# A change to a kernel

A Trainium2 kernel in Tile for eight cores. Each change is traced through the code before it is run; then its result is given, and at the end why.

## The inputs

From the reference program:

~~~python
kernel_name = 'mk_metaformer_d1_conv_nhwc256_r4_6ef7ac'
~~~

The reference program's inputs, by name, type and shape, before any split over the cores:

~~~text
x: bfloat16 [4, 48, 48, 64]
L0_conv_W_qkv: bfloat16 [64, 192]
L0_conv_b_qkv: bfloat16 [192]
L0_conv_W_proj: bfloat16 [64, 64]
L0_conv_b_proj: bfloat16 [64]
L0_ffn_router_w: bfloat16 [8, 64]
L0_ffn_w1: bfloat16 [8, 682, 64]
L0_ffn_w2: bfloat16 [8, 64, 682]
L0_ffn_w3: bfloat16 [8, 682, 64]
~~~

## The kernel

This version passes the check below.

~~~python
import numpy as np
import ml_dtypes
import concourse.bass as bass
from concourse import mybir
F32 = mybir.dt.float32
BF = mybir.dt.bfloat16
F16 = mybir.dt.float16
U16 = mybir.dt.uint16
U32 = mybir.dt.uint32
ALU = mybir.AluOpType
ACT = mybir.ActivationFunctionType
AX = mybir.AxisListType
CAP = 168
HT = 114
NE = 8
CH = (2, 0, 1)
SCALE = 8 ** -0.5
def input_shard_spec():
    return {"x": (("core_a", "core_b"), None, None, None)}
def _consts():
    p = np.arange(128)
    inv = 1.0 / 10000.0 ** (np.arange(2) / 2.0)
    n = np.arange(64)
    d = p % 8
    pos = np.where(d[:, None] < 4, (n // 8)[None, :], (n % 8)[None, :])
    ang = pos * inv[d % 2][:, None]
    f = np.zeros((128, 0), np.float32)
    cols = {}
    def add(store, name, a):
        cols[name] = (store["w"], a.shape[1])
        store["a"].append(a)
        store["w"] += a.shape[1]
    fs = {"a": [], "w": 0}
    add(fs, "cos", np.cos(ang).astype(np.float32))
    add(fs, "sin", np.sin(ang).astype(np.float32))
    h = (p % 64) // 8
    add(fs, "hmask", (h[:, None] == np.arange(8)[None, :]).astype(np.float32))
    add(fs, "eoff", np.tile(CAP * np.arange(1, 9, dtype=np.float32)[None, :], (128, 1)))
    add(fs, "io8", np.tile(1.0 * np.arange(8, dtype=np.float32)[None, :], (128, 1)))
    add(fs, "qmask", (p[:, None] // 16 == np.arange(8)[None, :]).astype(np.float32))
    add(fs, "mhalf", np.full((128, 4), -0.5, np.float32))
    add(fs, "identf", np.eye(128, dtype=np.float32)[:, 0:9])
    bs = {"a": [], "w": 0}
    add(bs, "ident", np.eye(128))
    add(bs, "tri", 1.0 * (p[:, None] < p[None, :]))
    add(bs, "eofb", np.tile(CAP * np.arange(8)[None, :], (128, 1)))
    reg = np.where(n // 8 < 4, 0, np.where(n // 8 < 6, 1, 2))
    oh = (np.arange(3)[:, None] == reg[None, :]) * 1.0
    r1 = np.zeros((8, 128))
    r1[:3] = np.tile(oh, (1, 2))
    r2 = np.zeros((8, 512))
    r2[:3] = np.tile(-1e30 * (1 - oh), (1, 8))
    ss = {"a": [], "w": 0}
    add(ss, "noh", -np.kron(np.eye(8), np.ones((1, 64))))
    add(ss, "reg1", r1)
    add(ss, "reg2", r2)
    sa = np.concatenate(ss["a"], 1).astype(ml_dtypes.bfloat16)
    fa = np.concatenate(fs["a"], 1).astype(np.float32)
    ba = np.concatenate(bs["a"], 1).astype(ml_dtypes.bfloat16)
    io = (p[:, None] % 16 == p[None, :] % 16).astype(np.float16)
    return fa, ba, sa, io, cols
def kernel(tc, ins, outs):
    nc = tc.nc
    out = outs[0]
    fa, ba, sa, io, cols = _consts()
    sa_d = nc.inline_tensor(sa, "const_small")
    fa_d = nc.inline_tensor(fa, "const_f32")
    ba_d = nc.inline_tensor(ba, "const_bf16")
    io_d = nc.inline_tensor(io, "const_f16")
    import contextlib
    with contextlib.ExitStack() as es:
        cst = es.enter_context(tc.sbuf_pool(name="cst", bufs=1))
        wk = es.enter_context(tc.sbuf_pool(name="wk", bufs=1))
        ps = es.enter_context(tc.psum_pool(name="ps", bufs=1))
        V, A, G, T = nc.vector, nc.scalar, nc.gpsimd, nc.tensor
        SL = NE * CAP
        x = ins["x"]
        pid = nc.sync.partition_id()
        hh = pid % 2
        xf = x[0].rearrange("h w c -> (h w) c").rearrange("(t a p) c -> a p t c", a=2, p=128)
        xa = cst.tile([128, 9, 64], BF, name="xa")
        nc.sync.dma_start(out=xa[:, 6:9, :], in_=xf[bass.ds(hh, 1), :, 6:9, :].squeeze(0))
        nc.sync.dma_start(out=xa[:, 0:6, :], in_=xf[bass.ds(hh, 1), :, 0:6, :].squeeze(0))
        ba_s = cst.tile([128, ba.shape[1]], BF, name="ba_s")
        A.dma_start(out=ba_s[:], in_=ba_d[:, :])
        fa_s = cst.tile([128, fa.shape[1]], F32, name="fa_s")
        A.dma_start(out=fa_s[:], in_=fa_d[:, :])
        sa_s = cst.tile([128, sa.shape[1]], BF, name="sa_s")
        V.memset(sa_s[:], 0.0)
        A.dma_start(out=sa_s[0:8, :], in_=sa_d[:, :])
        ones = cst.tile([128, 384], BF, name="ones")
        V.memset(ones[:], 1.0)
        mxa = cst.tile([128, 3, 128], BF, name="mxa")
        V.memset(mxa[:], 0.0)
        def cf(name):
            o, w = cols[name]
            return fa_s[:, o:o + w]
        def cb(name):
            o, w = cols[name]
            return ba_s[:, o:o + w]
        def cs(name, r):
            o, w = cols[name]
            return sa_s[0:r, o:o + w]
        wqkv = cst.tile([65, 192], BF, name="wqkv")
        G.dma_start(out=wqkv[0:64, :], in_=ins["L0_conv_W_qkv"][:, :])
        G.dma_start(out=wqkv[64:65, :], in_=ins["L0_conv_b_qkv"][:].unsqueeze(0))
        wp = cst.tile([65, 64], BF, name="wp")
        G.dma_start(out=wp[0:64, :], in_=ins["L0_conv_W_proj"][:, :])
        G.dma_start(out=wp[64:65, :], in_=ins["L0_conv_b_proj"][:].unsqueeze(0))
        rw = cst.tile([8, 64], BF, name="rw")
        G.dma_start(out=rw[:], in_=ins["L0_ffn_router_w"][:, :])
        io_s = cst.tile([128, 128], F16, name="io_s")
        G.dma_start(out=io_s[:], in_=io_d[:, :])
        xr2 = x[0].rearrange("(r a) w c -> a r (w c)", a=2)
        xres = cst.tile([128, 3, 3, 64], BF, name="xres")
        for i in CH:
            r0 = 8 * i + 2
            segs = [(0, 8, r0)] if i < 2 else [(0, 6, r0), (6, 8, 0)]
            for (a, b, r) in segs:
                nc.sync.dma_start(
                    out=xres[16 * a:16 * b, i].rearrange("p s c -> p (s c)"),
                    in_=xr2[bass.ds(hh, 1), r:r + b - a, :].squeeze(0).rearrange("r (k d) -> r k d", k=16))
        wT, wtail = [], []
        WO = 16
        for t_, nm in enumerate(("L0_ffn_w1", "L0_ffn_w3")):
            t = cst.tile([128, 1, WO + 2736], BF, name=f"T{nm}")
            u = cst.tile([128, 1, 16], BF, name=f"U{nm}")
            flat = ins[nm][:, :, :].rearrange("e h c -> (e h c)")
            wf = flat[0:2728 * 128].rearrange("(r k) -> r k", k=128) if t_ == 0 else flat[64:64 + 2727 * 128].rearrange("(r k) -> r k", k=128)
            last = 2728 - t_
            V.memset(t[:, 0, WO + 2727:], 0.0)
            nc.sync.dma_start_transpose(out=t[:, :, WO:WO + 2720], in_=wf[0:2720, :])
            nc.sync.dma_start_transpose(out=u[:], in_=wf[last - 16:last, :])
            wT.append(t)
            wtail.append(u)
        fl3 = ins["L0_ffn_w3"][:, :, :].rearrange("e h c -> (e h c)")
        edge = cst.tile([128, 1], BF, name="edge")
        G.dma_start(out=edge[64:128, :], in_=fl3[0:64].unsqueeze(1))
        G.dma_start(out=edge[0:64, :], in_=fl3[5455 * 64:5456 * 64].unsqueeze(1))
        w2n = cst.tile([128, 4, 684], BF, name="w2n")
        V.memset(w2n[:, :, 682:684], 0.0)
        nc.sync.dma_start(out=w2n[:, :, 0:682], in_=ins["L0_ffn_w2"][:, :, :].rearrange("e c h -> (e c) h").rearrange("(g p) h -> p g h", p=128))
        w2T = cst.tile([HT, 6, NE, 2, 64], BF, name="w2T")
        zz = cst.tile([96, SL // 96 * 128], BF, name="zz")
        xd, xg = [], []
        for c in range(3):
            t = tc.dram_tile([SL, 128], BF, name=f"xd{c}")
            xd.append(t)
            xg.append(cst.tile([128, 1, SL], BF, name=f"xg{c}"))
        def zero_xd():
            with tc.issue_after(rs_i[-1].ins):
                G.memset(zz[:], 0.0)
            for t in xd:
                nc.sync.dma_start(out=t[:, :].rearrange("(p a) c -> p (a c)", p=96), in_=zz[:])
        def prep_w(g):
            for hf in range(2):
                tp = ps.tile([HT, 3, 128], BF, name="w2tp", tag="m0")
                for k in range(3):
                    o = 2 * HT * k + hf
                    T.transpose(tp[:, k, :], w2n[:, g, o:o + 2 * HT - 1:2], cb("ident"))
                A.copy(w2T[:, 3 * hf:3 * hf + 3, 2 * g:2 * g + 2, 0], tp[:].rearrange("p q (e c) -> p q e c", e=2))
                V.tensor_copy(w2T[:, 3 * hf:3 * hf + 3, 2 * g:2 * g + 2, 1], w2T[:, 3 * hf:3 * hf + 3, 2 * g:2 * g + 2, 0])
        wr = cst.tile([65, 128], BF, name="wr")
        wv4 = wqkv[:, 0:128].rearrange("p (a b c) -> p a b c", b=2, c=2)
        wr4 = wr[:, :].rearrange("p (a b c) -> p a b c", b=2, c=2)
        V.tensor_scalar(wr4[:, :, 0, :], wv4[:, :, 1, :], -1.0, None, ALU.mult)
        V.tensor_copy(wr4[:, :, 1, :], wv4[:, :, 0, :])
        rwx = cst.tile([9, 64], F32, name="rwx")
        rsum = cst.tile([8, 1], F32, name="rsum")
        rwT = cst.tile([64, 9], F32, name="rwT")
        rhi = cst.tile([65, 9], BF, name="rhi")
        rlo = cst.tile([65, 9], BF, name="rlo")
        wpT = cst.tile([64, 65], F32, name="wpT")
        m2f = cst.tile([65, 9], F32, name="m2f")
        mhi = cst.tile([65, 9], BF, name="mhi")
        mlo = cst.tile([65, 9], BF, name="mlo")
        def prep_router():
            V.memset(rwx[:], -1.0 / 64.0)
            V.tensor_reduce(rsum[:], rw[:], AX.X, ALU.add)
            V.tensor_scalar(rsum[:], rsum[:], -1.0 / 64.0, None, ALU.mult)
            V.tensor_scalar(rwx[0:8, :], rw[:], rsum[:], None, ALU.add)
            rt_ps = ps.tile([64, 9], F32, name="rt_ps", tag="w0")
            T.transpose(rt_ps[:], rwx[:], cf("identf")[0:9, 0:9])
            V.tensor_copy(rwT[:], rt_ps[:])
            V.tensor_copy(rhi[0:64], rwT[:])
            V.tensor_tensor(rlo[0:64], rwT[:], rhi[0:64], ALU.subtract)
            V.memset(rhi[64:65], 0.0)
            V.memset(rlo[64:65], 0.0)
            wpt_ps = ps.tile([64, 66], BF, name="wpt_ps", tag="w0")
            T.transpose(wpt_ps[:, 0:65], wp[:], cb("ident")[0:65, 0:65])
            V.tensor_copy(wpT[:], wpt_ps[:, 0:65])
            m2_ps = ps.tile([65, 9], F32, name="m2_ps", tag="w0")
            T.matmul(m2_ps[:], lhsT=wpT[:], rhs=rwT[:], start=True, stop=True)
            V.tensor_copy(m2f[:], m2_ps[:])
            V.tensor_copy(mhi[:], m2f[:])
            V.tensor_tensor(mlo[:], m2f[:], mhi[:], ALU.subtract)
        xnT, V2, QKbd, atw = [], [], [], []
        for c in range(3):
            t = cst.tile([65, 384], BF, name=f"xnT{c}")
            A.copy(t[64:65, :], ones[64:65, :])
            xnT.append(t)
            t = cst.tile([128, 3, 128], BF, name=f"QKbd{c}")
            V.memset(t[0:64, :, 64:128], 0.0)
            V.memset(t[64:128, :, 0:64], 0.0)
            QKbd.append(t)
        for c in range(3):
            t = cst.tile([128, 3, 2, 4, 2, 9], BF, name=f"V2{c}")
            V.memset(t[:], 0.0)
            V.memset(t[0:64, :, :, :, 0, 8:9], 1.0)
            V.memset(t[64:128, :, :, :, 1, 8:9], 1.0)
            V2.append(t)
            t = cst.tile([65, 384], BF, name=f"atw{c}")
            A.copy(t[64:65, :], ones[64:65, :])
            atw.append(t)
        xrTs = []
        for c in range(3):
            t = cst.tile([65, 384], BF, name=f"xrT{c}")
            A.activation(t[64:65, :], ones[64:65, :], ACT.Copy, scale=0.0)
            xrTs.append(t)
        yT = cst.tile([128, 3, NE, CAP], BF, name="yT")
        x2a = cst.tile([128, 3, 3, 64], F32, name="x2a")
        gat = cst.tile([128, 3, 2, 3], F32, name="gat")
        grw = cst.tile([128, 3, 2, 3], F32, name="grw")
        Ma = cst.tile([128, 3, 3, 8], BF, name="Ma")
        oha = cst.tile([128, 3, 2, 3, 8], F32, name="oha")
        xnda = cst.tile([128, 3, 3, 2, 64], BF, name="xnda")
        wid = cst.tile([128, 3, 24], U16, name="wid")
        mhalf = cf("mhalf")
        last_exp = []
        mt_i = []
        pe_last = []
        rs_i = []
        cnt = [0]
        def rsqrt(ci, dst, ssq, eps):
            v = wk.tile([128, 3], F32, name=f"rsv{ci}")
            V.tensor_scalar(v[:], ssq, 1.0 / 64.0, eps, ALU.mult, ALU.add)
            with tc.high_priority():
                rs_i.append(G.tensor_tensor(dst, v[:], mhalf[:, 0:3], ALU.pow))
        def chunk(ci):
            i = CH[ci]
            nt = lambda shape, dt, name: wk.tile(shape, dt, name=f"{name}{ci}")
            pt = lambda shape, dt, name, tag: ps.tile(shape, dt, name=name, tag=f"{tag}{ci}")
            xt = xa[:, 3 * i:3 * i + 3, :]
            s = nt([128, 3], F32, "ln_s")
            V.tensor_reduce(s[:], xt, AX.X, ALU.add)
            xc = nt([128, 3, 64], F32, "ln_xc")
            V.scalar_tensor_tensor(xc[:], s[:].unsqueeze(2).to_broadcast([128, 3, 64]), -1.0 / 64.0, xt, ALU.mult, ALU.add)
            sq = nt([128, 3, 64], F32, "ln_sq")
            V.tensor_tensor(sq[:], xc[:], xc[:], ALU.mult)
            ssq = nt([128, 3], F32, "ln_ssq")
            V.tensor_reduce(ssq[:], sq[:], AX.X, ALU.add)
            rs = nt([128, 3], F32, "ln_rs")
            rsqrt(ci, rs[:], ssq[:], 1e-6)
            xn = nt([128, 3, 64], BF, "xn")
            V.tensor_tensor(xn[:], xc[:], rs[:].unsqueeze(2).to_broadcast([128, 3, 64]), ALU.mult)
            yield
            tp = pt([64, 384], BF, "tp", "m")
            for j in range(3):
                T.transpose(tp[:, 128 * j:128 * j + 128], xn[:, j, :], cb("ident"))
            XT = xnT[ci]
            A.copy(XT[0:64, :], tp[:])
            XT3 = XT[:].rearrange("p (j t) -> p j t", j=3)
            t1 = nt([128, 6, 64], BF, "rope1")
            t2 = nt([128, 6, 64], BF, "rope2")
            rot = nt([128, 6, 64], BF, "rot")
            for (w, dst, tab, tg) in ((wqkv, t1, "cos", "m"), (wr, t2, "sin", "m")):
                qk = pt([128, 2, 192], F32, "qk", tg)
                for a in range(2):
                    for g in range(2):
                        T.matmul(qk[64 * g:64 * g + 64, a, :], lhsT=w[:, 64 * a:64 * a + 64],
                                 rhs=XT3[:, :, 64 * g:64 * g + 64], start=True, stop=True)
                V.tensor_tensor(dst[:], qk[:].rearrange("p a (j n) -> p (a j) n", j=3), cf(tab).unsqueeze(1).to_broadcast([128, 6, 64]), ALU.mult)
            V.tensor_tensor(rot[:], t1[:], t2[:], ALU.add)
            yield
            bd = QKbd[ci]
            for g in range(2):
                G.tensor_copy(bd[64 * g:64 * g + 64, :, 64 * g:64 * g + 64], rot[64 * g:64 * g + 64, 0:3])
            ex = nt([128, 3, 8, 64], BF, "qkex")
            hm = cf("hmask")
            for h in (7, 0, 1, 2, 6, 3, 4, 5):
                if h >= 6:
                    A.activation(ex[:, :, h, :], rot[:, 3:6], ACT.Copy, scale=hm[:, h:h + 1])
                else:
                    V.tensor_scalar(ex[:, :, h, :], rot[:, 3:6], hm[:, h:h + 1], None, ALU.mult)
            vp = pt([128, 3, 2, 4, 8], F32, "vp", "m")
            wv = wqkv[:, 128:192].rearrange("p (a b d) -> p b a d", b=2, d=8)
            for j in range(3):
                for a in range(2):
                    for b in range(2):
                        T.matmul(vp[64 * b:64 * b + 64, j, a], lhsT=XT3[:, j, 64 * a:64 * a + 64], rhs=wv[:, b], start=True, stop=True)
            v2 = V2[ci]
            for b in range(2):
                A.copy(v2[64 * b:64 * b + 64, :, :, :, b, 0:8].rearrange("p j a h d -> p (j a) h d"), vp[64 * b:64 * b + 64].rearrange("p j a h d -> p (j a) h d"))
            xrp = pt([64, 384], BF, "xrp", "m")
            for q in range(3):
                T.transpose(xrp[:, 128 * q:128 * q + 128], xres[:, i, q, :], cb("ident"))
            xrT = xrTs[ci]
            A.copy(xrT[0:64, :], xrp[:])
            yield
            pv = pt([128, 3, 4, 2, 2, 9], F32, "pv", "m")
            at = nt([128, 3, 4, 2, 8], BF, "at")
            msk = (i == 2)
            for j in range(3):
                S = ps.tile([128, 512], F32, name="S", tag=("s0", "w0", "s1", "s2")[(3 * ci + j) % 4])
                cnt[0] += 1
                T.matmul(S[:], lhsT=bd[:, j, :], rhs=ex[:, j].rearrange("p h n -> p (h n)"), start=True, stop=not msk)
                if msk:
                    T.matmul(S[:], lhsT=cs("reg1", 128), rhs=cs("reg2", 128), start=False, stop=True)
                mx = mxa[:, ci]
                V.tensor_reduce(mx[:, 0:8], S[:].rearrange("p (h n) -> p h n", h=8), AX.X, ALU.max)
                mt = ps.tile([128, 128], BF, name="mt", tag="w1")
                T.transpose(mt[:], mx, cb("ident"))
                mT = nt([128, 128], BF, "mT")
                mt_i.append(V.tensor_copy(mT[:], mt[:]))
                T.matmul(S[:], lhsT=mT[:], rhs=cs("noh", 128), start=False, stop=True, skip_group_check=True)
                Pr = nt([128, 512], BF, f"Pr{j}_")
                last_exp.append(A.activation(Pr[:], S[:], ACT.Exp, scale=SCALE))
                PT = nt([128, 4, 128], BF, f"PT{j}_")
                nc.sync.dma_start_transpose(out=PT[:], in_=Pr[:])
                yield
                for h in range(4):
                    T.matmul(pv[:, j, h].rearrange("p a b d -> p a (b d)"), lhsT=PT[:, h, :], rhs=v2[:, j, :, h].rearrange("p a b d -> p a (b d)"), start=True, stop=True)
            rec = nt([128, 12, 2, 2], F32, "rec")
            pv5 = pv[:].rearrange("p j h a b d -> p (j h) a b d")
            V.reciprocal(rec[:], pv5[:, :, :, :, 8])
            for a in range(2):
                V.tensor_tensor(at[64 * a:64 * a + 64].rearrange("p j h b d -> p (j h) b d"), pv5[64 * a:64 * a + 64, :, a, :, 0:8],
                                rec[64 * a:64 * a + 64, :, a].unsqueeze(3).to_broadcast([64, 12, 2, 8]), ALU.mult)
            atp = pt([64, 3, 2, 64], BF, "atp", "m")
            for j in range(3):
                atp_i = T.transpose(atp[:, j].rearrange("p g n -> p (g n)"), at[:, j].rearrange("p h b d -> p (h b d)"), cb("ident"))
            pe_last.append(atp_i)
            AW = atw[ci][0:64, :].rearrange("p (s w) -> p s w", s=8)
            for j in range(3):
                src = atp[:, j].rearrange("p g (s u) -> p g s u", s=8)
                for (u0, u1) in ([(0, 8)] if j < 2 else [(0, 6), (6, 8)]):
                    w0 = (16 * j + 4 + 2 * u0) % 48
                    dst = AW[:, :, w0:w0 + 2 * (u1 - u0)].rearrange("p s (u g) -> p g s u", g=2)
                    A.copy(dst, src[:, :, :, u0:u1])
            yield
            A3 = atw[ci][:].rearrange("p (t s) -> p t s", s=3)
            raw = pt([128, 3, 9], F32, "raw", "m")
            for q in range(3):
                xs = xrT[:, 128 * q:128 * q + 128]
                T.matmul(raw[:, q, :], lhsT=xs, rhs=rhi[:], start=True, stop=False)
                T.matmul(raw[:, q, :], lhsT=xs, rhs=rlo[:], start=False, stop=False)
                T.matmul(raw[:, q, :], lhsT=A3[:, :, q], rhs=mhi[:], start=False, stop=False)
                T.matmul(raw[:, q, :], lhsT=A3[:, :, q], rhs=mlo[:], start=False, stop=True)
            raws = nt([128, 3, 9], F32, "raws")
            V.tensor_copy(raws[:], raw[:])
            pr = pt([128, 3, 64], F32, "pr", "m")
            for q in range(3):
                T.matmul(pr[:, q, :], lhsT=A3[:, :, q], rhs=wp[:], start=True, stop=True)
            x2 = x2a[:, ci]
            V.tensor_tensor(x2, pr[:], xres[:, i], ALU.add)
            sq = nt([128, 3, 64], F32, "ln_sq")
            ssq = nt([128, 3], F32, "ln_ssq")
            for q in range(3):
                A.activation(sq[:, q], x2[:, q], ACT.Square, bias=raws[:, q, 8:9], accum_out=ssq[:, q:q + 1])
            rs = nt([128, 3], F32, "ln_rs")
            rsqrt(ci, rs[:], ssq[:], 1e-5)
            xc = nt([128, 3, 64], F32, "ln_xc")
            V.tensor_tensor(xc[:], x2, raws[:, :, 8:9].to_broadcast([128, 3, 64]), ALU.add)
            yield
            B8 = [128, 3, 8]
            t8 = nt([128, 3, 8], F32, "t8")
            e8 = nt([128, 3, 8], U32, "e8")
            for q in range(3):
                V.max(t8[:, q, :], raws[:, q, 0:8])
            for q in range(3):
                V.max_index(e8[:, q, :], t8[:, q, :], raws[:, q, 0:8])
            oh = oha[:, ci]
            V.tensor_tensor(oh, e8[:, :, 0:2].rearrange("p q k -> p k q").unsqueeze(3).to_broadcast([128, 2, 3, 8]),
                            cf("io8").unsqueeze(1).unsqueeze(1).to_broadcast([128, 2, 3, 8]), ALU.is_equal)
            M = Ma[:, ci]
            V.tensor_tensor(M, oh[:, 0], oh[:, 1], ALU.add)
            rk = pt([128, 3, 8], F32, "rk", "m")
            for q in range(3):
                T.matmul(rk[:, q, :], lhsT=ones[0:1, 0:128], rhs=cb("eofb")[0:1, :], start=True, stop=False)
                T.matmul(rk[:, q, :], lhsT=cb("tri"), rhs=M[:, q, :], start=False, stop=(q == 0))
                for qp in range(q):
                    T.matmul(rk[:, q, :], lhsT=ones[:, 0:128], rhs=M[:, qp, :], start=False, stop=(qp == q - 1))
            xnd = xnda[:, ci]
            V.tensor_tensor(xnd[:, :, 0, :], xc[:], rs[:].unsqueeze(2).to_broadcast([128, 3, 64]), ALU.mult)
            A.copy(xnd[:, :, 1, :], xnd[:, :, 0, :])
            B28 = [128, 2, 3, 8]
            rks = nt([128, 3, 8], F32, "rks")
            inv = nt([128, 3, 8], F32, "inv")
            V.tensor_tensor(inv[:], rk[:], cf("eoff").unsqueeze(1).to_broadcast(B8), ALU.is_ge)
            V.scalar_tensor_tensor(rks[:], inv[:], 65536.0, rk[:], ALU.mult, ALU.add)
            tt = nt(B28, F32, "tt")
            idr = nt([128, 2, 3], F32, "idr")
            V.tensor_tensor(tt[:], oh, rks[:].unsqueeze(1).to_broadcast(B28), ALU.mult)
            V.tensor_reduce(idr[:], tt[:], AX.X, ALU.add)
            iu = nt([128, 2, 3], U32, "iu")
            V.tensor_copy(iu[:], idr[:])
            yield
            scs = []
            nfree = (4, 3, 6)[ci]
            for q in range(3):
                for k in range(2):
                  with tc.issue_after(rs_i[4 + ci].ins) if len(scs) >= nfree else contextlib.nullcontext():
                    sc = G.indirect_dma_start(xd[ci][:, :], bass.IndirectOffsetOnAxis(ap=iu[:, k, q:q + 1], axis=0),
                                              xnd[:, q].rearrange("p a c -> p (a c)"), None, oob_is_err=False)
                    for o in scs:
                        tc.declare_no_dep(sc.ins, o.ins, reason="disjoint rows")
                    scs.append(sc)
            xt_i = nc.sync.dma_start_transpose(out=xg[ci][:], in_=xd[ci][:, :])
            for o in scs:
                tc.add_manual_dep(xt_i.ins, o.ins.name, mybir.DependencyInfo(mybir.DependencyClass.Sync, mybir.DependencyReason.DATA), reason="gather after all scatters")
            yield
            d9 = nt([128, 3, 9], F32, "d9")
            V.tensor_tensor(d9[:, :, 0:8], raws[:, :, 0:8], t8[:, :, 0:1].to_broadcast(B8), ALU.subtract)
            V.tensor_tensor(d9[:, :, 8], t8[:, :, 1], t8[:, :, 0], ALU.subtract)
            V.tensor_tensor(d9[:], d9[:], rs[:].unsqueeze(2).to_broadcast([128, 3, 9]), ALU.mult)
            th = nt([128, 3, 9], F32, "th")
            A.activation(th[:], d9[:], ACT.Tanh, scale=0.5)
            z = nt([128, 3, 9], F32, "z")
            V.tensor_scalar(z[:], th[:], -1.0, 1.0, ALU.mult, ALU.add)
            V.reciprocal(z[:], z[:])
            V.scalar_tensor_tensor(z[:], th[:], 1.0, z[:], ALU.add, ALU.mult)
            Z = nt([128, 3], F32, "Z")
            V.tensor_reduce(Z[:], z[:, :, 0:8], AX.X, ALU.add)
            den = nt([128, 3], F32, "den")
            V.scalar_tensor_tensor(den[:], Z[:], 1e-9, z[:, :, 8], ALU.mult, ALU.add)
            V.tensor_scalar(den[:], den[:], 1.0, None, ALU.add)
            gt = grw[:, ci]
            V.reciprocal(gt[:, 0, :], den[:])
            V.tensor_tensor(gt[:, 1, :], gt[:, 0, :], z[:, :, 8], ALU.mult)
            val = nt([128, 2, 3], F32, "val")
            V.tensor_scalar(val[:], idr[:], 60000.0, None, ALU.is_lt)
            V.tensor_tensor(gat[:, ci], gt, val[:], ALU.mult)
            idx = nt([128, 2, 3], F32, "idx")
            V.tensor_scalar(idx[:], idr[:], float(SL - 1), None, ALU.min)
            D = nt([128, 6, 8], F16, "D")
            V.tensor_tensor(D[:], idx[:].rearrange("p k s -> p (k s)").unsqueeze(2).to_broadcast([128, 6, 8]), cf("qmask").unsqueeze(1).to_broadcast([128, 6, 8]), ALU.mult)
            for k in range(2):
                wps = pt([128, 24], F32, "wps", "m")
                T.matmul(wps[:], lhsT=io_s[:], rhs=D[:, 3 * k:3 * k + 3, :].rearrange("p a b -> p (a b)"), start=True, stop=True)
                V.tensor_copy(wid[64 * k:64 * k + 64, ci, :], wps[64 * k:64 * k + 64, :])
            yield
        def tails():
            for t_, (u, t) in enumerate(zip(wtail, wT)):
                with tc.issue_after(last_exp[0].ins):
                    A.copy(t[:, 0, WO + 2720:WO + 2728 - t_], u[:, 0, 8 + t_:16])
            with tc.issue_after(last_exp[0].ins):
                A.copy(wT[1][64:128, 0, WO - 1:WO], edge[64:128, :])
            with tc.issue_after(last_exp[0].ins):
                A.copy(wT[1][0:64, 0, WO + 2727:WO + 2728], edge[0:64, :])
        HB = [("w0", "w1"), ("s0", "s1"), ("m1", "m2")]
        yps = {}
        def ffn_h(c, e, hf):
            hb = HB[(2 * (NE * c + e) + hf) % 3]
            h1 = ps.tile([HT, 3, CAP], F32, name="h1", tag=hb[0])
            h3 = ps.tile([HT, 3, CAP], F32, name="h3", tag=hb[1])
            for m in range(3):
                r = WO + 341 * e + HT * m
                for (hp, w, p) in ((h1, wT[0], hf), (h3, wT[1], 1 - hf)):
                    lo = 64 * p
                    rr = r - (1 if (hp is h3 and hf == 0) else 0)
                    T.matmul(hp[:, m, :], lhsT=w[lo:lo + 64, 0, rr:rr + HT], rhs=xg[c][lo:lo + 64, 0, e * CAP:(e + 1) * CAP], start=True, stop=True)
            hs_t = wk.tile([HT, 3, CAP], BF, name="hsil", bufs=4)
            hh_t = wk.tile([HT, 3, CAP], BF, name="hprod", bufs=4)
            with tc.issue_after(last_exp[-1].ins):
                A.activation(hs_t[:], h1[:], ACT.Silu)
            V.tensor_tensor(hh_t[:], hs_t[:], h3[:], ALU.mult)
            return hh_t
        def ytag():
            cnt[0] += 1
            return ("m0", "s2")[cnt[0] % 2]
        def ffn_y(c, e, hf, ht):
            if e % 3 == 0 and hf == 0:
                yps[c] = ps.tile([128, 3, CAP], F32, name="yp", tag=ytag())
            yp = yps[c]
            for m in range(3):
                T.matmul(yp[:, e % 3, :], lhsT=w2T[:, 3 * hf + m, e].rearrange("p d c -> p (d c)"),
                         rhs=ht[:, m, :], start=(hf == 0 and m == 0), stop=(hf == 1 and m == 2))
            if hf == 1 and (e % 3 == 2 or e == NE - 1):
                eb = e - e % 3
                A.copy(yT[:, c, eb:e + 1, :], yp[:, 0:e + 1 - eb, :])
        obs = []
        def combine(ci):
            g = wk.tile([128, 384], BF, name="yg", bufs=2)
            G.indirect_copy(g[:], yT[:, ci].rearrange("p e c -> p (e c)"), wid[:, ci, :], True)
            pab = ps.tile([128, 3, 2, 64], F32, name="pab", tag=ytag())
            o1 = wk.tile([128, 3, 64], F32, name="o1", bufs=2)
            ob = cst.tile([128, 3, 64], BF, name=f"ob{ci}")
            for q in range(3):
                T.matmul(pab[:, q].rearrange("p k c -> p (k c)"), lhsT=g[:, 128 * q:128 * q + 128], rhs=cb("ident"), start=True, stop=True)
            for q in range(3):
                V.scalar_tensor_tensor(o1[:, q, :], pab[:, q, 0], gat[:, ci, 0, q:q + 1], x2a[:, ci, q, :], ALU.mult, ALU.add)
            for q in range(3):
                V.scalar_tensor_tensor(ob[:, q, :], pab[:, q, 1], gat[:, ci, 1, q:q + 1], o1[:, q, :], ALU.mult, ALU.add)
            obs.append(ob)
        def spill_flag():
            ct = ps.tile([1, 24], F32, name="ct", tag=ytag())
            for q in range(3):
                T.matmul(ct[:].rearrange("p (c e) -> p c e", c=3), lhsT=ones[:, 0:1], rhs=Ma[:, :, q, :], start=(q == 0), stop=(q == 2))
            cm = cst.tile([1, 1], F32, name="cm")
            V.tensor_reduce(cm[:], ct[:], AX.X, ALU.max)
            ci_ = cst.tile([1, 1], mybir.dt.int32, name="cmi")
            V.tensor_copy(ci_[:], cm[:])
            return ci_
        def spill_fix():
            sx = cst.tile([128, 384], BF, name="sx")
            go = cst.tile([128, 2, 3, 8], F32, name="sgo")
            dg = cst.tile([128, 2, 3], F32, name="sdg")
            with tc.For_i(0, 3) as ci:
                xnd = xnda[:, bass.ds(ci, 1)].squeeze(1)
                sp = ps.tile([128, 384], BF, name="spx", tag="w0")
                for q in range(3):
                    T.transpose(sp[:, 128 * q:128 * q + 128], xnd[:, q].rearrange("p a c -> p (a c)"), cb("ident"))
                A.copy(sx[:], sp[:])
                V.tensor_tensor(dg[:], grw[:, bass.ds(ci, 1)].squeeze(1), gat[:, bass.ds(ci, 1)].squeeze(1), ALU.subtract)
                V.tensor_tensor(go[:], oha[:, bass.ds(ci, 1)].squeeze(1), dg[:].unsqueeze(3).to_broadcast([128, 2, 3, 8]), ALU.mult)
                V.tensor_tensor(go[:, 0], go[:, 0], go[:, 1], ALU.add)
                with tc.For_i(0, NE) as e:
                    hp = []
                    wst = wk.tile([128, 2, 342], BF, name="wst")
                    for t, w in enumerate(wT):
                        V.tensor_copy(wst[0:64, t], w[0:64, 0, bass.ds(WO + 341 * e, 342)])
                        V.tensor_copy(wst[64:128, t], w[64:128, 0, bass.ds(WO - t + 341 * e, 342)])
                    w2st = wk.tile([HT, 6, 64], BF, name="w2st")
                    V.tensor_copy(w2st[:], w2T[:, :, bass.ds(e, 1), 0, :].squeeze(2))
                    for m in range(6):
                        r = HT * (m % 3)
                        pr2 = []
                        for t, w in enumerate(wT):
                            lo = 64 * ((m // 3) ^ t)
                            h = ps.tile([HT, 384], F32, name=f"sh{t}", tag=HB[m % 3][t])
                            T.matmul(h[:], lhsT=wst[lo:lo + 64, t, r:r + HT], rhs=sx[lo:lo + 64, :], start=True, stop=True)
                            pr2.append(h)
                        u = wk.tile([HT, 384], BF, name="shs", bufs=2)
                        A.activation(u[:], pr2[0][:], ACT.Silu)
                        v = wk.tile([HT, 384], BF, name="shp", bufs=6)
                        V.tensor_tensor(v[:], u[:], pr2[1][:], ALU.mult)
                        hp.append(v)
                    y = ps.tile([128, 3, 64], F32, name="sy", tag="m0")
                    for q in range(3):
                        for m in range(6):
                            T.matmul(y[:, q], lhsT=hp[m][:, 128 * q:128 * q + 128], rhs=w2st[:, m], start=(m == 0), stop=(m == 5))
                    x2 = x2a[:, bass.ds(ci, 1)].squeeze(1)
                    t3 = wk.tile([128, 3, 64], F32, name="st3")
                    V.tensor_tensor(t3[:], y[:], go[:, 0, :, bass.ds(e, 1)].to_broadcast([128, 3, 64]), ALU.mult)
                    V.tensor_tensor(x2, x2, t3[:], ALU.add)
        gens = [chunk(ci) for ci in range(3)]
        def run(ci, n):
            for _ in range(n):
                next(gens[ci], None)
        run(0, 1)
        run(1, 1)
        run(2, 1)
        zero_xd()
        run(0, 5)
        run(1, 5)
        with tc.issue_after(mt_i[4].ins):
            prep_router()
        run(2, 5)
        run(0, 3)
        run(1, 2)
        run(0, 1)
        run(1, 1)
        tails()
        for g in range(4):
            prep_w(g)
        run(2, 2)
        run(1, 1)
        run(2, 2)
        seq = [(c, e) for c in range(3) for e in range(NE)]
        halves = [(c, e, hf) for (c, e) in seq for hf in range(2)]
        done = {}
        nh = 0
        warm = ps.tile([128, 512], F32, name="warm", tag="s2")
        for _ in range(60):
            with tc.issue_after(pe_last[2].ins):
                T.matmul(warm[:, 0:128], lhsT=ones[:, 0:128], rhs=cb("ident"), start=True, stop=True)
        N = len(halves)
        def ffn(n0, n1):
            with tc.manual_schedule(engines={mybir.EngineType.PE}):
                for n in range(n0, n1):
                    if n < N:
                        done[n] = ffn_h(*halves[n])
                    for m in ([n - 4, n - 3] if n >= 4 and n % 2 == 0 else []):
                        c, e, hf = halves[m]
                        ffn_y(c, e, hf, done[m])
                        if c > 0 and e == 2 and hf == 1:
                            combine(c - 1)
        KIF = 2 * NE + 3
        ffn(0, 6)
        cmi = spill_flag()
        over = nc.values_load(cmi[0:1, 0:1], min_val=0, max_val=384)
        run(0, 1)
        run(1, 1)
        run(2, 1)
        ffn(6, KIF)
        with tc.If(over > CAP):
            spill_fix()
        ffn(KIF, N + 4)
        with tc.manual_schedule(engines={mybir.EngineType.PE}):
            combine(2)
        every = [cst.tile([128, 8, 192], BF, name=f"ev{c}") for c in range(3)]
        with tc.collective(replica_groups=[list(range(8))], shared_outs=[e[:] for e in every], sems=3) as cc:
            for c in range(3):
                cc.remote_dma_broadcast_einops(every[c][:], obs[c][:].rearrange("p s c -> p (s c)"), remote_sem=cc.sems[c], repeat="R p f -> S p R f")
            for c in range(3):
                cc.wait_inc(cc.sems[c], 16, acquire=[every[c][:]])
        q = 0
        for c in range(3):
            i = CH[c]
            for r in range(8):
                b, h_ = r // 2, r % 2
                segs = [(0, 8)] if i < 2 else [(0, 6), (6, 8)]
                for (a0, a1) in segs:
                    h0 = (16 * i + 4 + h_ + 2 * a0) % 48
                    dst = out[b, h0:h0 + 2 * (a1 - a0) - 1:2, :, :].rearrange("h w c -> h (w c)").rearrange("h (k d) -> h k d", k=16)
                    eng = nc.sync if c < 2 else (nc.scalar, nc.gpsimd)[q % 2]
                    q += 1 if c == 2 else 0
                    st = eng.dma_start(out=dst, in_=every[c][16 * a0:16 * a1, r, :])
                    if c < 2:
                        prev = st
                    else:
                        tc.add_manual_dep(st.ins, prev.ins.name, mybir.DependencyInfo(mybir.DependencyClass.Sync, mybir.DependencyReason.DATA), reason="stores in order")
~~~

## The check

Each version is built for the chip and then run in the instruction-level simulator with its race detector on. The run must end, and the outputs must be finite and agree with the reference within bounds. A version can fail by a data race, a semaphore race, a deadlock, NaN or inf, wrong values, a read of memory that it has not written, or a refusal by the build. The simulator fills memory that was never written with NaN and refuses most reads of bytes that still belong to an earlier tile. Tile gives a tile its slot at its first write; tiles of one tag take their slots in the order in which the code first writes them, while other ready work may be reordered; a deadlock over slots is found when the kernel is built.

## Change 1, to the kernel above

~~~diff
--- before.py
+++ after.py
@@ -11,6 +11,9 @@
 ACT = mybir.ActivationFunctionType
 AX = mybir.AxisListType
 CAP = 168
+SORTED = (164, 140, 132, 124, 116, 112, 104, 100)
+CAPS = ((CAP,) * 8, SORTED, SORTED)
+OFFS = tuple(tuple(sum(c[:e]) for e in range(9)) for c in CAPS)
 HT = 114
 NE = 8
 CH = (2, 0, 1)
@@ -35,7 +38,10 @@
     add(fs, "sin", np.sin(ang).astype(np.float32))
     h = (p % 64) // 8
     add(fs, "hmask", (h[:, None] == np.arange(8)[None, :]).astype(np.float32))
-    add(fs, "eoff", np.tile(CAP * np.arange(1, 9, dtype=np.float32)[None, :], (128, 1)))
+    for c in range(2):
+        add(fs, f"eoff{c}", np.tile(np.array(OFFS[c][1:], np.float32)[None, :], (128, 1)))
+    add(fs, "tie", np.tile(np.arange(8, dtype=np.float32)[None, :] / 16, (128, 1)))
+    add(fs, "capt", np.tile(np.array(CAPS, np.float32).reshape(1, 24), (128, 1)))
     add(fs, "io8", np.tile(1.0 * np.arange(8, dtype=np.float32)[None, :], (128, 1)))
     add(fs, "qmask", (p[:, None] // 16 == np.arange(8)[None, :]).astype(np.float32))
     add(fs, "mhalf", np.full((128, 4), -0.5, np.float32))
@@ -43,7 +49,8 @@
     bs = {"a": [], "w": 0}
     add(bs, "ident", np.eye(128))
     add(bs, "tri", 1.0 * (p[:, None] < p[None, :]))
-    add(bs, "eofb", np.tile(CAP * np.arange(8)[None, :], (128, 1)))
+    for c in range(2):
+        add(bs, f"eofb{c}", np.tile(1.0 * np.array(OFFS[c][:8])[None, :], (128, 1)))
     reg = np.where(n // 8 < 4, 0, np.where(n // 8 < 6, 1, 2))
     oh = (np.arange(3)[:, None] == reg[None, :]) * 1.0
     r1 = np.zeros((8, 128))
@@ -73,7 +80,7 @@
         wk = es.enter_context(tc.sbuf_pool(name="wk", bufs=1))
         ps = es.enter_context(tc.psum_pool(name="ps", bufs=1))
         V, A, G, T = nc.vector, nc.scalar, nc.gpsimd, nc.tensor
-        SL = NE * CAP
+        SLS = [o[8] for o in OFFS]
         x = ins["x"]
         pid = nc.sync.partition_id()
         hh = pid % 2
@@ -122,13 +129,17 @@
                     in_=xr2[bass.ds(hh, 1), r:r + b - a, :].squeeze(0).rearrange("r (k d) -> r k d", k=16))
         wT, wtail = [], []
         WO = 16
+        wTT = cst.tile([128, 2, WO + 2736], BF, name="wTT")
+        wS = [None] + [cst.tile([128, 2, NE, 343], BF, name=f"wS{c}") for c in (1, 2)]
+        perm = [None] + [cst.tile([1, 8], mybir.dt.int32, name=f"perm{c}") for c in (1, 2)]
         for t_, nm in enumerate(("L0_ffn_w1", "L0_ffn_w3")):
-            t = cst.tile([128, 1, WO + 2736], BF, name=f"T{nm}")
+            t = wTT[:, t_:t_ + 1, :]
             u = cst.tile([128, 1, 16], BF, name=f"U{nm}")
             flat = ins[nm][:, :, :].rearrange("e h c -> (e h c)")
             wf = flat[0:2728 * 128].rearrange("(r k) -> r k", k=128) if t_ == 0 else flat[64:64 + 2727 * 128].rearrange("(r k) -> r k", k=128)
             last = 2728 - t_
             V.memset(t[:, 0, WO + 2727:], 0.0)
+            V.memset(t[:, 0, WO - 1:WO], 0.0)
             nc.sync.dma_start_transpose(out=t[:, :, WO:WO + 2720], in_=wf[0:2720, :])
             nc.sync.dma_start_transpose(out=u[:], in_=wf[last - 16:last, :])
             wT.append(t)
@@ -141,17 +152,18 @@
         V.memset(w2n[:, :, 682:684], 0.0)
         nc.sync.dma_start(out=w2n[:, :, 0:682], in_=ins["L0_ffn_w2"][:, :, :].rearrange("e c h -> (e c) h").rearrange("(g p) h -> p g h", p=128))
         w2T = cst.tile([HT, 6, NE, 2, 64], BF, name="w2T")
-        zz = cst.tile([96, SL // 96 * 128], BF, name="zz")
+        zz = cst.tile([128, 12 * 128], BF, name="zz")
         xd, xg = [], []
         for c in range(3):
-            t = tc.dram_tile([SL, 128], BF, name=f"xd{c}")
+            t = tc.dram_tile([SLS[c], 128], BF, name=f"xd{c}")
             xd.append(t)
-            xg.append(cst.tile([128, 1, SL], BF, name=f"xg{c}"))
+            xg.append(cst.tile([128, 1, SLS[c]], BF, name=f"xg{c}"))
         def zero_xd():
             with tc.issue_after(rs_i[-1].ins):
                 G.memset(zz[:], 0.0)
-            for t in xd:
-                nc.sync.dma_start(out=t[:, :].rearrange("(p a) c -> p (a c)", p=96), in_=zz[:])
+            for t, n in zip(xd, SLS):
+                a = next(a for a in range(1, 13) if n % a == 0 and n // a <= 128)
+                nc.sync.dma_start(out=t[:, :].rearrange("(p a) c -> p (a c)", a=a), in_=zz[0:n // a, 0:a * 128])
         def prep_w(g):
             for hf in range(2):
                 tp = ps.tile([HT, 3, 128], BF, name="w2tp", tag="m0")
@@ -217,7 +229,7 @@
             t = cst.tile([65, 384], BF, name=f"xrT{c}")
             A.activation(t[64:65, :], ones[64:65, :], ACT.Copy, scale=0.0)
             xrTs.append(t)
-        yT = cst.tile([128, 3, NE, CAP], BF, name="yT")
+        yT = [cst.tile([128, SLS[c]], BF, name=f"yT{c}") for c in range(3)]
         x2a = cst.tile([128, 3, 3, 64], F32, name="x2a")
         gat = cst.tile([128, 3, 2, 3], F32, name="gat")
         grw = cst.tile([128, 3, 2, 3], F32, name="grw")
@@ -373,20 +385,38 @@
             V.tensor_tensor(oh, e8[:, :, 0:2].rearrange("p q k -> p k q").unsqueeze(3).to_broadcast([128, 2, 3, 8]),
                             cf("io8").unsqueeze(1).unsqueeze(1).to_broadcast([128, 2, 3, 8]), ALU.is_equal)
             M = Ma[:, ci]
+            B28 = [128, 2, 3, 8]
+            if ci > 0:
+                Me = nt([128, 3, 8], BF, "Me")
+                V.tensor_tensor(Me[:], oh[:, 0], oh[:, 1], ALU.add)
+                ce = pt([128, 8], F32, "ce", "m")
+                for q in range(3):
+                    T.matmul(ce[:], lhsT=ones[:, 0:128], rhs=Me[:, q, :], start=(q == 0), stop=(q == 2))
+                ca = nt([128, 8], F32, "ca")
+                V.tensor_tensor(ca[:], ce[:], cf("tie"), ALU.subtract)
+                gr = nt([128, 8, 8], F32, "gr")
+                V.tensor_tensor(gr[:], ca[:].unsqueeze(1).to_broadcast([128, 8, 8]), ca[:].unsqueeze(2).to_broadcast([128, 8, 8]), ALU.is_gt)
+                er = nt([128, 8], F32, "er")
+                V.tensor_reduce(er[:], gr[:], AX.X, ALU.add)
+                orr = nt(B28, F32, "orr")
+                rsel = nt([128, 2, 3], F32, "rsel")
+                V.tensor_tensor(orr[:], oh, er[:].unsqueeze(1).unsqueeze(1).to_broadcast(B28), ALU.mult)
+                V.tensor_reduce(rsel[:], orr[:], AX.X, ALU.add)
+                V.tensor_tensor(orr[:], rsel[:].unsqueeze(3).to_broadcast(B28), cf("io8").unsqueeze(1).unsqueeze(1).to_broadcast(B28), ALU.is_equal)
+                oh = orr[:]
             V.tensor_tensor(M, oh[:, 0], oh[:, 1], ALU.add)
             rk = pt([128, 3, 8], F32, "rk", "m")
             for q in range(3):
-                T.matmul(rk[:, q, :], lhsT=ones[0:1, 0:128], rhs=cb("eofb")[0:1, :], start=True, stop=False)
+                T.matmul(rk[:, q, :], lhsT=ones[0:1, 0:128], rhs=cb(f"eofb{min(ci, 1)}")[0:1, :], start=True, stop=False)
                 T.matmul(rk[:, q, :], lhsT=cb("tri"), rhs=M[:, q, :], start=False, stop=(q == 0))
                 for qp in range(q):
                     T.matmul(rk[:, q, :], lhsT=ones[:, 0:128], rhs=M[:, qp, :], start=False, stop=(qp == q - 1))
             xnd = xnda[:, ci]
             V.tensor_tensor(xnd[:, :, 0, :], xc[:], rs[:].unsqueeze(2).to_broadcast([128, 3, 64]), ALU.mult)
             A.copy(xnd[:, :, 1, :], xnd[:, :, 0, :])
-            B28 = [128, 2, 3, 8]
             rks = nt([128, 3, 8], F32, "rks")
             inv = nt([128, 3, 8], F32, "inv")
-            V.tensor_tensor(inv[:], rk[:], cf("eoff").unsqueeze(1).to_broadcast(B8), ALU.is_ge)
+            V.tensor_tensor(inv[:], rk[:], cf(f"eoff{min(ci, 1)}").unsqueeze(1).to_broadcast(B8), ALU.is_ge)
             V.scalar_tensor_tensor(rks[:], inv[:], 65536.0, rk[:], ALU.mult, ALU.add)
             tt = nt(B28, F32, "tt")
             idr = nt([128, 2, 3], F32, "idr")
@@ -394,6 +424,13 @@
             V.tensor_reduce(idr[:], tt[:], AX.X, ALU.add)
             iu = nt([128, 2, 3], U32, "iu")
             V.tensor_copy(iu[:], idr[:])
+            if ci > 0:
+                pq = nt([1, 8, 8], F32, "pq")
+                V.tensor_tensor(pq[:], er[0:1].unsqueeze(1).to_broadcast([1, 8, 8]), cf("io8")[0:1].unsqueeze(2).to_broadcast([1, 8, 8]), ALU.is_equal)
+                V.tensor_tensor(pq[:], pq[:], cf("io8")[0:1].unsqueeze(1).to_broadcast([1, 8, 8]), ALU.mult)
+                pf = nt([1, 8], F32, "pf")
+                V.tensor_reduce(pf[:], pq[:], AX.X, ALU.add)
+                V.tensor_copy(perm[ci][:], pf[:])
             yield
             scs = []
             nfree = (4, 3, 6)[ci]
@@ -431,7 +468,7 @@
             V.tensor_scalar(val[:], idr[:], 60000.0, None, ALU.is_lt)
             V.tensor_tensor(gat[:, ci], gt, val[:], ALU.mult)
             idx = nt([128, 2, 3], F32, "idx")
-            V.tensor_scalar(idx[:], idr[:], float(SL - 1), None, ALU.min)
+            V.tensor_scalar(idx[:], idr[:], float(SLS[ci] - 1), None, ALU.min)
             D = nt([128, 6, 8], F16, "D")
             V.tensor_tensor(D[:], idx[:].rearrange("p k s -> p (k s)").unsqueeze(2).to_broadcast([128, 6, 8]), cf("qmask").unsqueeze(1).to_broadcast([128, 6, 8]), ALU.mult)
             for k in range(2):
@@ -447,41 +484,58 @@
                 A.copy(wT[1][64:128, 0, WO - 1:WO], edge[64:128, :])
             with tc.issue_after(last_exp[0].ins):
                 A.copy(wT[1][0:64, 0, WO + 2727:WO + 2728], edge[0:64, :])
+        def perm_load(c, eng):
+            return nc.values_load_multi_w_load_instructions(perm[c][0:1, :], engines=[eng], min_val=0, max_val=7,
+                                                            skip_runtime_bounds_check_because="the table is a permutation of 0..7 by construction")[1]
+        def stage(c):
+            rs_ = perm_load(c, mybir.EngineType.SP)
+            for r in range(NE):
+                nc.sync.dma_start(out=wS[c][:, :, r, :], in_=wTT[:, :, bass.ds(rs_[r] * 341 + (WO - 1), 343)])
         HB = [("w0", "w1"), ("s0", "s1"), ("m1", "m2")]
         yps = {}
         def ffn_h(c, e, hf):
             hb = HB[(2 * (NE * c + e) + hf) % 3]
-            h1 = ps.tile([HT, 3, CAP], F32, name="h1", tag=hb[0])
-            h3 = ps.tile([HT, 3, CAP], F32, name="h3", tag=hb[1])
+            cp, o = CAPS[c][e], OFFS[c][e]
+            h1 = ps.tile([HT, 3, cp], F32, name="h1", tag=hb[0])
+            h3 = ps.tile([HT, 3, cp], F32, name="h3", tag=hb[1])
             for m in range(3):
-                r = WO + 341 * e + HT * m
-                for (hp, w, p) in ((h1, wT[0], hf), (h3, wT[1], 1 - hf)):
+                r = (WO + 341 * e if c == 0 else 1) + HT * m
+                for (hp, t, p) in ((h1, 0, hf), (h3, 1, 1 - hf)):
                     lo = 64 * p
                     rr = r - (1 if (hp is h3 and hf == 0) else 0)
-                    T.matmul(hp[:, m, :], lhsT=w[lo:lo + 64, 0, rr:rr + HT], rhs=xg[c][lo:lo + 64, 0, e * CAP:(e + 1) * CAP], start=True, stop=True)
-            hs_t = wk.tile([HT, 3, CAP], BF, name="hsil", bufs=4)
-            hh_t = wk.tile([HT, 3, CAP], BF, name="hprod", bufs=4)
+                    w = wTT[lo:lo + 64, t, rr:rr + HT] if c == 0 else wS[c][lo:lo + 64, t, e, rr:rr + HT]
+                    T.matmul(hp[:, m, :], lhsT=w, rhs=xg[c][lo:lo + 64, 0, o:o + cp], start=True, stop=True)
+            hs_f = wk.tile([HT, 3 * CAP], BF, name="hsil", bufs=4)
+            hh_f = wk.tile([HT, 3 * CAP], BF, name="hprod", bufs=4)
+            hs_t = hs_f[:, 0:3 * cp].rearrange("p (m c) -> p m c", m=3)
+            hh_t = hh_f[:, 0:3 * cp].rearrange("p (m c) -> p m c", m=3)
             with tc.issue_after(last_exp[-1].ins):
-                A.activation(hs_t[:], h1[:], ACT.Silu)
-            V.tensor_tensor(hh_t[:], hs_t[:], h3[:], ALU.mult)
+                A.activation(hs_t, h1[:], ACT.Silu)
+            V.tensor_tensor(hh_t, hs_t, h3[:], ALU.mult)
             return hh_t
         def ytag():
             cnt[0] += 1
             return ("m0", "s2")[cnt[0] % 2]
+        pregs = {}
         def ffn_y(c, e, hf, ht):
+            eb = e - e % 3
+            o, b, cp = OFFS[c][e], OFFS[c][eb], CAPS[c][e]
             if e % 3 == 0 and hf == 0:
-                yps[c] = ps.tile([128, 3, CAP], F32, name="yp", tag=ytag())
+                w = OFFS[c][min(eb + 3, NE)] - b
+                yps[c] = ps.tile([128, w], F32, name="yp", tag=ytag())
             yp = yps[c]
+            if c > 0 and c not in pregs:
+                pregs[c] = perm_load(c, mybir.EngineType.PE)
             for m in range(3):
-                T.matmul(yp[:, e % 3, :], lhsT=w2T[:, 3 * hf + m, e].rearrange("p d c -> p (d c)"),
+                w = w2T[:, 3 * hf + m, e] if c == 0 else w2T[:, 3 * hf + m, bass.ds(pregs[c][e], 1)].squeeze(1)
+                T.matmul(yp[:, o - b:o - b + cp], lhsT=w.rearrange("p d c -> p (d c)"),
                          rhs=ht[:, m, :], start=(hf == 0 and m == 0), stop=(hf == 1 and m == 2))
             if hf == 1 and (e % 3 == 2 or e == NE - 1):
-                eb = e - e % 3
-                A.copy(yT[:, c, eb:e + 1, :], yp[:, 0:e + 1 - eb, :])
+                A.copy(yT[c][:, b:o + cp], yp[:])
         obs = []
         def combine(ci):
             g = wk.tile([128, 384], BF, name="yg", bufs=2)
-            G.indirect_copy(g[:], yT[:, ci].rearrange("p e c -> p (e c)"), wid[:, ci, :], True)
+            G.indirect_copy(g[:], yT[ci][:], wid[:, ci, :], True)
             pab = ps.tile([128, 3, 2, 64], F32, name="pab", tag=ytag())
             o1 = wk.tile([128, 3, 64], F32, name="o1", bufs=2)
             ob = cst.tile([128, 3, 64], BF, name=f"ob{ci}")
@@ -497,7 +551,10 @@
             for q in range(3):
                 T.matmul(ct[:].rearrange("p (c e) -> p c e", c=3), lhsT=ones[:, 0:1], rhs=Ma[:, :, q, :], start=(q == 0), stop=(q == 2))
             cm = cst.tile([1, 1], F32, name="cm")
-            V.tensor_reduce(cm[:], ct[:], AX.X, ALU.max)
+            cx = cst.tile([1, 24], F32, name="cx")
+            V.tensor_tensor(cx[:], ct[:], cf("capt")[0:1], ALU.subtract)
+            V.tensor_reduce(cm[:], cx[:], AX.X, ALU.max)
+            V.tensor_scalar(cm[:], cm[:], 0.0, None, ALU.max)
             ci_ = cst.tile([1, 1], mybir.dt.int32, name="cmi")
             V.tensor_copy(ci_[:], cm[:])
             return ci_
@@ -563,9 +620,11 @@
         tails()
         for g in range(4):
             prep_w(g)
+        stage(1)
         run(2, 2)
         run(1, 1)
         run(2, 2)
+        stage(2)
         seq = [(c, e) for c in range(3) for e in range(NE)]
         halves = [(c, e, hf) for (c, e) in seq for hf in range(2)]
         done = {}
@@ -593,7 +652,7 @@
         run(1, 1)
         run(2, 1)
         ffn(6, KIF)
-        with tc.If(over > CAP):
+        with tc.If(over > 0):
             spill_fix()
         ffn(KIF, N + 4)
         with tc.manual_schedule(engines={mybir.EngineType.PE}):
~~~

### Trace

1. Hunks in order.
 - `SORTED`, `CAPS`, `OFFS`: per-chunk capacities and offsets.
 - `_consts`: `eoff0/1`, `tie`, `capt` (f32); `eofb0/1` (bf16).
 - `SLS` replaces `SL`.
 - `wTT` holds both transposed weights; `wS[1..2]` and `perm[1..2]` are new; column `WO - 1` gets a memset.
 - `zz`, `xd`, `xg`, `zero_xd` are resized; `yT` becomes three tiles.
 - `chunk`: for `ci > 0`, PSUM tile `ce` (tag m1/m2), the ranks `er`, the rank one-hot `orr`, then `perm`.
 - `idx` clamps at `SLS[ci] - 1`.
 - `perm_load`, `stage`: register loads and eight SBUF-to-SBUF DMAs per chunk on SP.
 - `ffn_h`, `ffn_y`, `combine`: variable widths and a register-indexed `w2T`.
 - `spill_flag`: `cx`, `capt`. The driver gains two `stage` calls and `over > 0`.

2. Offsets. SORTED accumulates to 0, 164, 304, 436, 560, 676, 788, 892, 992, so `SLS` = [1344, 992, 992]. Is `eofb1` exact in bf16? Every entry is a multiple of 4 whose quotient is at most 223, which fits 8 significant bits. For chunk 0, 168*7 = 1176 = 8*147 also fits. The offsets are exact. `capt` reshapes to c*8+rank, the layout of `ct`.

3. Zeroing. For n = 1344 the search gives a = 12 (112 partitions, 1536 columns); for 992 it gives a = 8 (124 partitions, 1024 columns). `zz` is [128, 1536], so both slices fit and every `xd` row is written. The gather transpose takes 992 = 62*16 rows of 2-byte data; the Trainium skill's DMA page asks for a multiple of 16 and 32-byte SBUF alignment, and a row of `xg` is 1984 = 62*32 bytes.

4. Weights in `wTT`. Does the second plane break the transpose's alignment? One plane is 2752*2 = 5504 = 172*32 bytes and `WO` adds 32 bytes, so the destination stays aligned. Writers: column 15 by the new memset in both planes, then `edge` for plane 1, partitions 64 to 127. For plane 1 the tail copy ends at 2742 and the edge copy writes 2743 in partitions 0 to 63.

5. `stage` reads `bass.ds(rs_[r] * 341 + (WO - 1), 343)`. Rank value 0 reads 15..357; value 7 reads 2402..2744, inside 2752. All those columns are written by step 4. `tails()` precedes `stage(1)` in the code, so Tile records the read after those copies. No later write to `wTT` exists. Destination `wS[c][:, :, r, :]` is [128, 2, 343], with partitions in dim 0 only and equal shapes.

6. Is `perm` written before it is loaded? Chunk yields: 1 after `xn`, 2 after `rot`, 3 after `xrT`, 4 to 6 in the j loop, 7 after `atp`, 8 after the second norm, 9 after `perm`, 10 after the scatters, 11 at the end. Chunk 1 runs 1+5+2+1 = 9 before `stage(1)`. Chunk 2 runs 6, then 2 and 2, reaching 10 before `stage(2)`. Both tables are written in code order before their loads.

7. Ranking arithmetic. `ce` sums `ones` times `Me`, so every partition holds the same counts. `ca` subtracts e/16, so ties cannot occur (7/16 < 1). `gr[p,a,b]` = ca[b] > ca[a], and its X sum gives the number of larger experts: a permutation 0..7. `pq[a,b]` tests er[b] == a, times b, so `perm[a]` is the expert at rank a. `orr` is reduced to `rsel` before being overwritten by the equality; both are Vector accesses through one tile, which Tile orders. `ce` is the only PSUM input of its instruction.

8. Which uses of `oh` need the expert and which the rank? `oha` keeps expert one-hots and only `spill_fix` reads it, with expert-indexed weights. `Ma` and `tt` use `orr`, rank order, matching `capt` and `eofb1`. Slots: `rk` at or beyond `eoff1` gains 65536, so `iu` exceeds 991 and the scatter drops it with `oob_is_err=False`. Gather indices clamp to 991, exact in fp16. The gate is zeroed by `val`, and the gathered value is finite because `xd` was zeroed.

9. `ffn_h` for c = 1. r = 1 + 114m; m = 2 reaches 229+114 = 343, the staged width. For `h3` with hf = 0, rr starts at 0, staged column `WO - 1 + 341*expert`, equal to the old address. The extra column past 341 meets the zero pad of `w2n`. `h1` is at most 3*168*4 = 2016 bytes, one bank. The flat `hsil` views are contiguous and their three parts match `ht[:, m, :]`.

10. `ffn_y`. Group widths for c > 0 are 436, 352 and 204; the largest is 1744 bytes. Experts inside a group run one after another, both halves complete, so a later `start` clears bits only of finished columns; the Trainium skill's PSUM page says data stays. The copies cover 0..436, 436..788 and 788..992, so all of `yT` is written. The moving operand is `ht`; the stationary `w2T[:, 3 * hf + m, bass.ds(pregs[c][e], 1)].squeeze(1)` flattens to 128 contiguous columns.

11. Registers across the `If`. Could `pregs[1]` be loaded on one side only? `ffn(6, 19)` reaches n = 18, so m goes to 15, chunk 0's last half. Chunk 1's `ffn_y` first runs at n = 20, after the block and outside it. Both tables live give 16 PE values; the register limit is not printed, and the Trainium skill does not say.

12. Slots and cycles. `ce` enters tag m1/m2 between `pr` and `rk`; `pr` is released by `x2`, which does not depend on `ce`. On SP the stage DMAs wait for `perm` and the tails; `perm` needs the second norm of its own chunk, and those need only loads and transposes coded earlier on SP. No cycle forms. Ordinary DMAs beside the transposes need nothing, by the Trainium skill's DMA page.

13. `spill_flag`: `cx` = counts minus capacity, maximum, then floored at 0, an integer within 0..384. `over > 0` is true exactly when some rank overflows, and the fix multiplies `grw - gat` by the expert one-hot. Space grows by 2*10976 bytes of `wS`, less savings in `xg`, `yT` and `zz`; the growth is moderate.

14. Weighing. No fault followed from the lines. The riskiest new access is the register-addressed stationary read of `w2T`, with the `wS` copies beside it; it is closed by `perm` being a permutation 0..7, written before each `perm_load`. Residual doubt sits with register-addressed operands and register counts at build. The forecast is a pass.

Verdict before the run: it passes the check (chance of passing: 75 in 100).

### Result

The version passed the check.

## Why change 1 passed

A near version read memory that it had not written, or went out of bounds:

~~~text
concourse.bass_interp.WorkerFailure: Worker process crashed during simulation: 1 (exit code 1), 2 (exit code 1), 3 (exit code 1), 4 (exit code 1), 5 (exit code 1), 6 (exit code 1), 7 (exit code 1), 8 (exit code 1)
Worker 1 raised RuntimeError: Attempt to read data for sbuf tensor wTT_134 (id: 17) accessed memory that's partially uninitialized
(The other workers' errors are in this exception's `raised`, and on stderr.)
~~~

From that version to this one:

~~~diff
--- before.py
+++ after.py
@@ -140,4 +140,5 @@
             last = 2728 - t_
             V.memset(t[:, 0, WO + 2727:], 0.0)
+            V.memset(t[:, 0, WO - 1:WO], 0.0)
             nc.sync.dma_start_transpose(out=t[:, :, WO:WO + 2720], in_=wf[0:2720, :])
             nc.sync.dma_start_transpose(out=u[:], in_=wf[last - 16:last, :])
~~~

The easiest place to break was column 15 of `wTT`. `stage` copies `wTT[:, :, bass.ds(rs_[r] * 341 + (WO - 1), 343)]` over all 128 partitions and both planes. The table is a permutation of 0..7, so one copy per chunk has register value 0 and starts at 0*341 + 15 = 15.

The transposes start at column 16. The only other writer of column 15 is `A.copy(wT[1][64:128, 0, WO - 1:WO], edge[64:128, :])`, which covers plane 1, partitions 64 to 127. The line `V.memset(t[:, 0, WO - 1:WO], 0.0)` writes the rest: all of plane 0, and partitions 0 to 63 of plane 1.

The near version differs by that line alone, and its message says `wTT` was "partially uninitialized". The reading instruction is not named; it is a `stage` copy with value 0, since no other read of `wTT` touches the bytes that only the added line writes. The rule, from the check's text and the message, is that a DMA's read of an SBUF tile may not touch unwritten bytes, even ones no result uses. The matmuls use staged column 0 only for `h3` with `hf == 0`, on partitions 64 to 127 of plane 1, which for expert 0 `edge` supplies.

The earlier kernel read column 15 only there: `ffn_h` through `rr`, and `spill_fix` through `w[64:128, 0, bass.ds(WO - t + 341 * e, 342)]`.

The trace in hindsight. Steps 4 and 5 decided it: step 4 lists column 15's writers, "by the new memset in both planes, then `edge`", and step 5 shows rank value 0 reading 15..357. Step 14 ranked the `w2T` read as riskiest, with the `wS` copies beside it; the near run shows the fault on the source of those copies.

Step 8 is false in "only `spill_fix` reads it": through `oh`, `oha` is also read by `Me`, by the product into `orr`, and in chunk 0 by `M` and `tt`. Its conclusion stands, since chunks 1 and 2 use rank one-hots for `M` and `tt`.

Step 12 is false in "`perm` needs the second norm of its own chunk": `perm` comes from `er`, and so through `ce`, `Me` and `e8` from `raws`, which the norm's `rs` does not enter. No cycle forms all the same, since `raws` needs only loads and transposes coded earlier on SP.

Step 11 left the register limit open, and step 14 the register-addressed operands; the pass settles both for this build and simulator. On a chip: not run.

To carry over. When per-slice reads are replaced by one wider block copy at a register offset, take the smallest and largest register values and check that every partition, plane and column of the block has a writer, including padding that no later instruction uses.
